# A change to a kernel

A Trainium2 kernel in Tile. Each change is traced through the code before it is run; then its result is given, and at the end why.

## The inputs

From the reference program:

~~~python
kernel_name = 'mk_cond_resid_d2_seqx_r4_1578d0'
~~~

The reference program's inputs, by name, type and shape:

~~~text
x: float32 [8, 256, 1024]
condB_coeff: float32 [8]
itok_B_0_23: int32 [8]
mask_Bx4096x4096_ik1: int32 [8, 1024, 1024]
L0_cond_W: float32 [1024, 1024]
L0_cond_b: float32 [1024]
L1_cond_W: float32 [1024, 1024]
L1_cond_b: float32 [1024]
L1_cond_lora_As: float32 [32, 1024, 16]
L1_cond_lora_Bs: float32 [32, 16, 1024]
~~~

## The kernel

This version passes the check below.

~~~python
from contextlib import ExitStack, nullcontext
from itertools import chain, islice
import concourse.bass as bass
import concourse.tile as tile
from concourse import mybir
from concourse._compat import with_exitstack
from concourse.masks import make_identity
F32 = mybir.dt.float32
I32 = mybir.dt.int32
AF = mybir.ActivationFunctionType
ALU = mybir.AluOpType
P = 128
OH = 512
CG = 2
OQ = 256
BY_HALF = 3
SEVEN = (3, 4, 5, 6, 7)
SCALING = 2.0
@with_exitstack
def kernel_body(
    ctx: ExitStack,
    tc: tile.TileContext,
    xT: bass.AP,
    coeff: bass.AP,
    itok: bass.AP,
    mask: bass.AP,
    w0T: bass.AP,
    b0: bass.AP,
    w1T: bass.AP,
    b1: bass.AP,
    lora_a: bass.AP,
    lora_b: bass.AP,
    outT: bass.AP,
):
    nc = tc.nc
    B, NG, _, _, T = xT.shape
    R = lora_b.shape[1]
    SLOTS = lora_b.shape[0]
    D = lora_b.shape[2]
    NC = D // P
    TPH = OH // P
    GB = 4
    NGROUP = B // GB
    S = 32
    const = ctx.enter_context(tc.tile_pool(name="const", bufs=1))
    mpool = ctx.enter_context(tc.tile_pool(name="mask", bufs=3))
    wpool = ctx.enter_context(tc.tile_pool(name="weff", bufs=3))
    xpool = ctx.enter_context(tc.tile_pool(name="x", bufs=2))
    ypool = ctx.enter_context(tc.tile_pool(name="y", bufs=1))
    tpool = ctx.enter_context(tc.tile_pool(name="T", bufs=6))
    spool = ctx.enter_context(tc.tile_pool(name="t", bufs=8))
    lpool = ctx.enter_context(tc.tile_pool(name="leaf", bufs=7))
    qpool = ctx.enter_context(tc.tile_pool(name="q", bufs=10))
    bpool = ctx.enter_context(tc.tile_pool(name="lb", bufs=1))
    dram = ctx.enter_context(tc.tile_pool(name="dram", bufs=1, space=bass.MemoryType.DRAM))
    psum = ctx.enter_context(tc.tile_pool(name="ps", bufs=8, space=bass.MemoryType.PSUM))
    c_row = const.tile([1, B], F32, tag="c_row", name="c_row")
    nc.scalar.dma_start(c_row, coeff)
    one_row = const.tile([1, P], F32, tag="one_row", name="one_row")
    nc.vector.memset(one_row, 1.0)
    h_sb = const.tile([P, T], F32, tag="h", name="h_sb")
    nc.vector.memset(h_sb, 0.0)
    idle_ps = psum.tile([P, T], F32, tag="ps", name="idle_ps")
    def idle(n: int):
        for _ in range(n):
            nc.tensor.matmul(idle_ps, lhsT=h_sb[:, :P], rhs=h_sb, start=True, stop=True)
    idle(1)
    c_ps = psum.tile([P, B], F32, tag="ps", name="c_ps")
    spread = nc.tensor.matmul(c_ps, lhsT=one_row, rhs=c_row, start=True, stop=True)
    with tc.issue_after(spread.ins):
        idle(3)
    two_c = const.tile([P, B], F32, tag="two_c", name="two_c")
    nc.vector.tensor_scalar_mul(two_c, c_ps, 2.0)
    neg_c = const.tile([P, B], F32, tag="neg_c", name="neg_c")
    nc.vector.tensor_scalar_mul(neg_c, c_ps, -1.0)
    itok_sb = const.tile([1, B], I32, tag="itok", name="itok_sb")
    b0_sb = const.tile([P, NC], F32, tag="b0", name="b0_sb")
    lb_pad = const.tile([P, D], F32, tag="lb", name="lb_pad")
    ones = const.tile([1, T], F32, tag="ones", name="ones")
    nc.gpsimd.memset(ones, 1.0)
    def begin_adapters(late):
        nc.vector.tensor_copy(lb_pad[:, :1], late)
        nc.vector.tensor_copy(h_sb[:, :1], late)
        nc.gpsimd.memset(lb_pad, 0.0)
        nc.gpsimd.memset(h_sb, 0.0)
        for i in range(GB):
            one = slice(i * S + R, i * S + R + 1)
            nc.gpsimd.dma_start(lb_pad[one, :], b1)
            nc.gpsimd.dma_start(h_sb[one, :], ones)
    ident = const.tile([P, P], F32, tag="ident", name="ident")
    make_identity(nc, ident)
    x_sb, m_sb, weff, raw, weff_at = {}, {}, {}, {}, {}
    anchors = {}
    w0_sb = const.tile([P, NC, D], F32, tag="w0", name="w0_sb")
    by_half = [(h, g) for h in range(2) for g in range(NG)]
    by_seven = [(0, 0), (0, 1), (0, 2), (0, 3), (1, 2), (1, 0), (1, 3), (1, 1)]
    pieces = [(0, None, c) for c in range(NC)]
    pieces += [(b, h, g) for b in range(1, B) for h, g in (by_seven if b in SEVEN else by_half)]
    def pair(name):
        return qpool.tile([P, 2, CG, OQ], F32, tag="q", name=name)
    def parts(k: int):
        return [slice(i, i + 1) for i in range(2)] if k < BY_HALF else [slice(0, 2)]
    def part(a, i: int):
        flat = a.rearrange("p i f -> (p i f)")
        return flat.rearrange("(i p f) -> i p f", i=2, p=P)[i]
    def w0_of(k: int):
        b, h, g = pieces[k]
        if b == 0:
            return w0_sb[:, g, :].rearrange("p (h o) -> p h o", h=2)
        return w0_sb[:, g * CG : (g + 1) * CG, h * OH : (h + 1) * OH]
    W1_ORDER = [
        (2 * i + u, 2 * j + v)
        for i, j in ((0, 0), (0, 1), (1, 1), (1, 0))
        for u in range(2)
        for v in range(2)
    ]
    def load(k: int):
        b, h, g = pieces[k]
        m_sb[k] = mpool.tile([P, 2, OH], I32, tag="m", name=f"m_{k}")
        last = (k + 1) % (GB * 2 * NG) == 0
        pairs = [(m_sb[k], mask[b, g if b == 0 else h * NG + g])]
        if b == 0:
            pairs.append((w0_of(k), w0T[g]))
        x_pair = g // CG if b == 0 and g % CG == 0 else g if h == 0 else None
        if x_pair is not None:
            x = x_sb[b, x_pair] = xpool.tile([P, CG, T], F32, tag=f"x{x_pair}", name=f"x_{b}_{x_pair}")
        if k < BY_HALF:
            for i in range(2):
                for t, a in pairs:
                    nc.sync.dma_start(t[:, i], part(a, i))
                if k == 0 and i == 0:
                    nc.scalar.dma_start(x[:, 0], part(xT[0, 0], 0))
                elif k == 0:
                    nc.sync.dma_start(x[:, 1], part(xT[0, 0], 1))
                elif x_pair is not None and i == 0:
                    nc.sync.dma_start(x, xT[b, x_pair])
        else:
            for t, a in pairs:
                sent = nc.sync.dma_start(t, a)
            if last:
                anchors["masks"] = sent
            if x_pair is not None:
                nc.sync.dma_start(x, xT[b, x_pair])
        if k == NG:
            nc.sync.dma_start(b0_sb, b0)
        if k == 2 * NG:
            nc.sync.dma_start(itok_sb, itok)
        for n, (q, r) in enumerate(W1_ORDER):
            if k == 0 and r % 2 == 0:
                two = pair(f"w1_{q}_{r // 2}")
                raw[q, r], raw[q, r + 1] = two[:, 0], two[:, 1]
            if k == 2 * NG + n // 2:
                nc.sync.dma_start(raw[q, r], w1T[q, r])
    def build(k: int):
        b, h, g = pieces[k]
        if k == 2 * NG:
            for c in range(NC):
                d = w0_sb[:, c, c * P : (c + 1) * P]
                with tc.issue_after(weff_at[k - 1].ins):
                    nc.vector.tensor_add(d, d, ident)
        if b not in SEVEN or (h == 0 and g < 3):
            pool, tag = wpool, "w"
        elif g >= NG // 2 or b < GB:
            pool, tag = tpool, "T"
        else:
            pool, tag = qpool, "q"
        w = pool.tile([P, CG, OH], F32, tag=tag, name=f"w_{k}")
        m = m_sb.pop(k)
        for i in parts(k):
            nc.scalar.activation(
                w[:, i], m[:, i], AF.Identity, bias=neg_c[:, b : b + 1], scale=two_c[:, b : b + 1]
            )
            weff_at[k] = nc.vector.tensor_add(w[:, i], w[:, i], w0_of(k)[:, i])
            anchors["weights"] = weff_at[k]
        weff[k] = w
    LOADS_AHEAD = 4
    BUILDS_AHEAD = 2
    n_pieces = len(pieces)
    def bank(name):
        return psum.tile([P, 2, T], F32, tag="ps", name=name)
    def first_layer(b: int, h: int, y, beside):
        ps = [bank(f"ps1_{b}_{h}_{i}") for i in range(TPH // 2)]
        for g in range(NG):
            k = (b * 2 + h) * NG + g
            if k + LOADS_AHEAD < n_pieces:
                load(k + LOADS_AHEAD)
            if k + BUILDS_AHEAD < n_pieces and pieces[k + BUILDS_AHEAD][0] not in SEVEN:
                build(k + BUILDS_AHEAD)
            w = weff.pop(k)
            for c in range(CG):
                for j in range(TPH):
                    first = g == 0 and c == 0
                    nc.tensor.matmul(
                        ps[j // 2][:, j % 2, :],
                        lhsT=w[:, c, j * P : (j + 1) * P],
                        rhs=x_sb[b, g][:, c, :],
                        start=first and j % 2 == 0,
                        stop=g == NG - 1 and c == CG - 1,
                        skip_group_check=True,
                    )
            beside(k)
        for j in range(TPH):
            ot = h * TPH + j
            nc.scalar.activation(
                y[:, j, :], ps[j // 2][:, j % 2, :], AF.Identity, bias=b0_sb[:, ot : ot + 1]
            )
    def first_batch(y, beside):
        ps = [bank(f"ps1_0_{i}") for i in range(NC // 2)]
        for c in range(NC):
            load(c + LOADS_AHEAD)
            build(c + BUILDS_AHEAD)
            w = weff.pop(c)
            for ot in range(NC):
                h, j = divmod(ot, TPH)
                nc.tensor.matmul(
                    ps[ot // 2][:, ot % 2, :],
                    lhsT=w[:, h, j * P : (j + 1) * P],
                    rhs=x_sb[0, c // CG][:, c % CG, :],
                    start=c == 0 and ot % 2 == 0,
                    stop=c == NC - 1,
                    skip_group_check=True,
                )
            beside(c)
        with tc.issue_after(weff_at[NC - 1 + BUILDS_AHEAD].ins):
            for ot in range(NC):
                h, j = divmod(ot, TPH)
                nc.vector.scalar_tensor_tensor(
                    y[h][:, j, :],
                    ps[ot // 2][:, ot % 2, :],
                    b0_sb[:, ot : ot + 1],
                    x_sb[0, ot // CG][:, ot % CG, :],
                    ALU.add,
                    ALU.add,
                )
    H = T // 2
    class Seven:
        def __init__(self, b: int):
            self.b = b
            self.w, self.t = {}, {}
            self.ps = {}
        def block(self, i, j, a):
            k = self.b * 2 * NG + pieces[self.b * 2 * NG : (self.b + 1) * 2 * NG].index(
                (self.b, i, 2 * j + a)
            )
            if k + LOADS_AHEAD < n_pieces:
                with behind("leaves"):
                    load(k + LOADS_AHEAD)
            build(k)
            self.w[f"a{i + 1}{j + 1}", a] = weff.pop(k)
        def weight_sum(self, n, op, x, y, a):
            if self.b < GB and n in ("s3", "s4"):
                s = self.w[x, a]
            elif self.b < GB and n == "s1" and a == 0:
                s = tpool.tile([P, CG, OH], F32, tag="T", name=f"{n}_{self.b}_{a}")
            else:
                s = qpool.tile([P, CG, OH], F32, tag="q", name=f"{n}_{self.b}_{a}")
            self.w[n, a] = s
            anchors["weights"] = op(s, self.w[x, a], self.w[y, a])
        def tokens(self, c, v):
            return x_sb[self.b, c][:, :, v * H : (v + 1) * H]
        def token_sum(self, n):
            t = self.t[n] = lpool.tile([P, TPH, H], F32, tag="l", name=f"{n}_{self.b}")
            for a in range(2):
                o = t[:, 2 * a : 2 * a + 2, :]
                x, y = {
                    "t1": lambda: (self.tokens(a, 1), self.tokens(a, 0)),
                    "t2": lambda: (self.tokens(2 + a, 1), self.t["t1"][:, 2 * a : 2 * a + 2, :]),
                    "t3": lambda: (self.tokens(2 + a, 1), self.tokens(a, 1)),
                    "t4": lambda: (self.tokens(2 + a, 0), self.t["t2"][:, 2 * a : 2 * a + 2, :]),
                }[n]()
                with behind("weights") if self.b < GB else nullcontext():
                    nc.vector.tensor_sub(o, x, y)
        def operands(self):
            add, sub = nc.vector.tensor_add, nc.vector.tensor_sub
            for j in range(2):
                for a in range(2):
                    self.block(0, j, a)
                    yield
            self.token_sum("t1")
            yield
            self.token_sum("t2")
            yield
            for a in range(2):
                self.block(1, 1, a)
                yield
                self.block(1, 0, a)
                yield
                self.weight_sum("s1", add, "a21", "a22", a)
                yield
                self.weight_sum("s2", sub, "s1", "a11", a)
                yield
            self.token_sum("t3")
            yield
            for a in range(2):
                self.weight_sum("s3", sub, "a11", "a21", a)
                yield
            for a in range(2):
                self.weight_sum("s4", sub, "a12", "s2", a)
                yield
            self.token_sum("t4")
            yield
        STEPS = 20
        def half(self, dest, left, right, a, first=False):
            if first and a == 0:
                self.ps[dest] = psum.tile([P, TPH, H], F32, tag="ps", name=f"{dest}7_{self.b}")
            ps, w = self.ps[dest], self.w[left, a]
            for c in range(CG):
                if isinstance(right, str):
                    r = self.t[right][:, 2 * a + c, :]
                else:
                    r = self.tokens(2 * right[0] + a, right[1])[:, c, :]
                for j in range(TPH):
                    anchors["products"] = nc.tensor.matmul(
                        ps[:, j, :],
                        lhsT=w[:, c, j * P : (j + 1) * P],
                        rhs=r,
                        start=first and a == 0 and c == 0 and j == 0,
                        stop=False,
                        skip_group_check=True,
                    )
        def out(self, i, v):
            return self.y[i][:, :, v * H : (v + 1) * H]
        def with_bias(self, i, v, ps):
            for j in range(TPH):
                ot = i * TPH + j
                nc.scalar.activation(
                    self.out(i, v)[:, j, :], ps[:, j, :], AF.Identity, bias=b0_sb[:, ot : ot + 1]
                )
        def add(self, i, v, ps):
            anchors["weights"] = nc.vector.tensor_add(self.out(i, v), ps, self.out(i, v))
        def products(self):
            ps = self.ps
            for a in range(2):
                self.half("X", "a11", (0, 0), a, first=True)
                yield
            self.with_bias(0, 0, ps["X"])
            for a in range(2):
                self.half("Y", "a12", (1, 0), a, first=True)
                yield
            with behind("weights") if self.b < GB else nullcontext():
                self.add(0, 0, ps["Y"])
            for a in range(2):
                self.half("X", "s2", "t2", a)
                yield
            self.with_bias(0, 1, ps["X"])
            for a in range(2):
                self.half("Z", "s1", "t1", a, first=True)
                yield
            self.with_bias(1, 1, ps["Z"])
            for a in range(2):
                self.half("X", "s3", "t3", a)
                yield
            self.add(1, 1, ps["X"])
            for a in range(2):
                self.half("Z", "s4", (1, 1), a)
                yield
            self.add(0, 1, ps["Z"])
            for a in range(2):
                self.half("X", "a22", "t4", a)
                yield
            self.with_bias(1, 0, ps["X"])
        HALVES = 14
    OPERANDS_AHEAD = 10
    FREE_OPERANDS = 7
    def behind(what: str):
        return tc.issue_after(anchors[what].ins) if what in anchors else nullcontext()
    class Sevens:
        def __init__(self, batches):
            self.batches = [Seven(b) for b in batches]
            self.operands = (None for batch in self.batches for _ in batch.operands())
            self.made = 0
        def begin(self, early: int):
            while self.made < early:
                with behind("layer"):
                    next(self.operands, None)
                self.made += 1
        def run(self, y, between):
            for i, batch in enumerate(self.batches):
                batch.y = y[batch.b % GB]
                between(batch.b)
                self.run_one(i, batch)
        def run_one(self, i, batch):
            products = batch.products()
            for n in range(Seven.HALVES):
                want = i * Seven.STEPS + n * Seven.STEPS // Seven.HALVES + OPERANDS_AHEAD
                while self.made < want:
                    with behind("turn") if self.made >= FREE_OPERANDS else nullcontext():
                        next(self.operands, None)
                    self.made += 1
                next(products)
            for _ in products:
                pass
    leaf_at = {}
    def keep(outer, inner, t):
        leaf_at[outer, inner] = dram.tile(
            [P, CG, OQ], F32, tag=f"{outer}{inner}", name=f"leaf_{outer}_{inner}"
        )
        nc.gpsimd.dma_start(leaf_at[outer, inner], t)
    later = []
    def combine_weights():
        quads = {
            f"A{i + 1}{j + 1}": {
                (u, v): raw[2 * i + u, 2 * j + v] for u in range(2) for v in range(2)
            }
            for i in range(2)
            for j in range(2)
        }
        def add_identity(blocks):
            for u in range(2):
                for c in range(CG):
                    d = blocks[u, u][:, c, c * P : (c + 1) * P]
                    nc.vector.tensor_add(d, d, ident)
                    yield
        def inner(name, blocks, own, place=None):
            a11, a12, a21, a22 = (blocks[u, v] for u in range(2) for v in range(2))
            s = {}
            for n in ("s1", "s2", "s3", "s4"):
                if place is None:
                    s[n] = lpool.tile([P, CG, OQ], F32, tag="l", name=f"{name}_{n}")
                else:
                    if n in ("s1", "s3"):
                        two = place(f"{name}_{n}")
                    s[n] = two[:, n in ("s2", "s4")]
                if n == "s1":
                    nc.vector.tensor_add(s[n], a21, a22)
                elif n == "s2":
                    nc.vector.tensor_sub(s[n], s["s1"], a11)
                elif n == "s3":
                    nc.vector.tensor_sub(s[n], a11, a21)
                else:
                    nc.vector.tensor_sub(s[n], a12, s["s2"])
                keep(name, n, s[n])
                yield
            for n, t in (("a11", a11), ("a12", a12), ("a22", a22)):
                if n in own:
                    keep(name, n, t)
        def two(name):
            return tpool.tile([P, 2, CG, OQ], F32, tag="T", name=name)
        def outer(name, op, x, y, out=None):
            if out is None:
                tiles = [two(f"{name}_{u}") for u in range(2)]
                out = {(u, v): tiles[u][:, v] for u in range(2) for v in range(2)}
            for uv in out:
                op(out[uv], x[uv], y[uv])
                yield
            quads[name] = out
        for i, j, name in ((0, 0, "A11"), (0, 1, "A12"), (1, 1, "A22")):
            for n, (u, v) in (("a11", (0, 0)), ("a12", (0, 1)), ("a22", (1, 1))):
                leaf_at[name, n] = w1T[2 * i + u, 2 * j + v]
        every = ("a11", "a12", "a22")
        yield from add_identity(quads["A11"])
        yield from inner("A11", quads["A11"], ("a11", "a22"))
        yield from inner("A12", quads["A12"], ())
        yield from add_identity(quads["A22"])
        yield from inner("A22", quads["A22"], ("a11", "a22"))
        yield from outer("S1", nc.vector.tensor_add, quads["A21"], quads["A22"])
        yield from inner("S1", quads["S1"], every)
        yield from outer("S2", nc.vector.tensor_sub, quads["S1"], quads["A11"])
        yield from inner("S2", quads["S2"], every)
        yield from outer("S4", nc.vector.tensor_sub, quads["A12"], quads["S2"], quads["A12"])
        def rest():
            yield from outer("S3", nc.vector.tensor_sub, quads["A11"], quads["A21"], quads["A21"])
            yield from inner("S4", quads["S4"], every, two)
            yield from inner("S3", quads["S3"], every, two)
        later.append(rest())
    la_of = {}
    def load_adapters(group: int, late):
        a = bpool.tile([P, GB, NC, R], F32, tag="la", name=f"la_{group}")
        nc.vector.tensor_copy(a[:, :, 0, 0], late.to_broadcast([P, GB]))
        if group:
            for i in range(GB):
                rows = slice(i * S, i * S + R)
                nc.vector.tensor_copy(lb_pad[rows, :1], late[rows])
        for i in range(GB):
            b = GB * group + i
            slot = nc.gpsimd.value_load(itok_sb[0:1, b : b + 1], min_val=0, max_val=SLOTS - 1)
            nc.gpsimd.dma_start(
                a[:, i].rearrange("p c r -> p (c r)"),
                lora_a[bass.ds(slot, 1)].rearrange("s p f -> (s p) f"),
            )
            nc.gpsimd.dma_start(
                lb_pad[i * S : i * S + R, :],
                lora_b[bass.ds(slot, 1)].rearrange("s r o -> (s r) o"),
            )
        la_of[group] = a
    class Right:
        def __init__(self, name, tiles):
            self.name = name
            self.b = {(u, v): tiles[v][:, 2 * u : 2 * u + 2, :] for u in range(2) for v in range(2)}
            self.t = {}
        def sums(self):
            b, t = self.b, self.t
            for n in ("t1", "t2", "t3", "t4"):
                t[n] = spool.tile([P, CG, T], F32, tag="t", name=f"{self.name}_{n}")
                if n == "t1":
                    nc.vector.tensor_sub(t[n], b[0, 1], b[0, 0])
                elif n == "t2":
                    nc.vector.tensor_sub(t[n], b[1, 1], t["t1"])
                elif n == "t3":
                    nc.vector.tensor_sub(t[n], b[1, 1], b[0, 1])
                else:
                    nc.vector.tensor_sub(t[n], b[1, 0], t["t2"])
                yield
    def second_layer(group: int, y, first, first_steps, second):
        a = la_of[group]
        halves = [[[y[2 * j + v][i] for v in range(2)] for j in range(2)] for i in range(2)]
        (b11, b12), (b21, b22) = halves
        left_leaf, right = {}, {}
        def load_leaves(name):
            for n in ("a11", "s1", "s2", "a12", "s3", "a22", "s4"):
                t = lpool.tile([P, CG, OQ], F32, tag="l", name=f"l{group}_{name}_{n}")
                anchors["leaves"] = nc.sync.dma_start(t, leaf_at[name, n])
                left_leaf[name, n] = t
        def big(name, x, y):
            tiles = []
            for v in range(2):
                t = tpool.tile([P, TPH, T], F32, tag="T", name=f"{name}_{group}_{v}")
                with behind("layer"):
                    nc.vector.tensor_sub(t, x[v], y[v])
                tiles.append(t)
            return tiles
        def product(ps, l, r, first=False, by_tile=False):
            order = [(c, j) for c in range(CG) for j in range(2)]
            if by_tile:
                order.sort(key=lambda cj: cj[1])
            with behind("products") if first else nullcontext():
                for c, j in order:
                    nc.tensor.matmul(
                        ps[:, j, :],
                        lhsT=l[:, c, j * P : (j + 1) * P],
                        rhs=r[:, c, :],
                        start=first and c == 0 and j == 0,
                        stop=False,
                        skip_group_check=True,
                    )
        def up(i, u, dest):
            ps = [bank(f"G{b}_{group}_{i}{u}") for b in range(GB)]
            for j in range(2):
                o = (2 * i + u) * OQ + j * P
                for b in range(GB):
                    rows = slice(b * S, (b + 1) * S)
                    nc.tensor.matmul(
                        ps[b][:, j, :],
                        lhsT=lb_pad[rows, o : o + P],
                        rhs=h_sb[rows, :],
                        start=j == 0,
                        stop=j == 1,
                        skip_group_check=True,
                    )
            for b in range(GB):
                nc.scalar.copy(dest[b // 2][u, b % 2], ps[b])
        def down():
            ph = bank(f"psh_{group}")
            for c in range(NC):
                for i in range(GB):
                    nc.tensor.matmul(
                        ph[i * S : i * S + R, 0, :],
                        lhsT=a[:, i, c, :],
                        rhs=y[i][c // TPH][:, c % TPH, :],
                        start=(c == 0),
                        stop=(c == NC - 1),
                    )
            for i in range(GB):
                rows = slice(i * S, i * S + R)
                nc.scalar.mul(h_sb[rows, :], ph[rows, 0, :], SCALING)
        banks = {}
        def begin(n, name, r):
            banks[n] = bank(f"X_{group}_{n}")
            product(banks[n], left_leaf[name, "a11"], r.b[0, 0], first=True)
        def read(out, ps, other=None):
            if other is None:
                return nc.scalar.copy(out, ps)
            own["reads"] = anchors["reads"] = nc.vector.tensor_add(out, ps, other)
            return anchors["reads"]
        def store(o, i, j, u, v, c=slice(0, CG), queue=nc.scalar):
            queue.dma_start(outT[GB * group + 2 * j + v, 2 * i + u][:, c], o)
        UV = [(0, 0), (0, 1), (1, 1), (1, 0)]
        def run(n, name, r, seed, out, dest=None, beside=None, early=None, mid=None, late=None, then=None):
            leaf = {k: left_leaf.pop((name, k)) for k in ("a11", "s1", "s2", "a12", "s3", "a22", "s4")}
            other = seed or {uv: None for uv in UV}
            beside = beside or iter(())
            X = banks.pop(n)
            def done(uv):
                if dest:
                    store(out[uv], *dest, *uv)
                if then:
                    then(uv)
            read(out[0, 0], X, other[0, 0])
            Z = bank(f"Z_{group}_{n}")
            product(Z, leaf["s1"], r.t["t1"], first=True)
            if early:
                early()
            product(X, leaf["s2"], r.t["t2"])
            next(beside, None)
            read(out[0, 1], X, other[0, 1])
            Y = bank(f"Y_{group}_{n}")
            product(Y, leaf["a12"], r.b[1, 0], first=True)
            read(out[0, 0], Y, out[0, 0])
            done((0, 0))
            if mid:
                mid()
            if n + 1 == len(plan):
                finish(X, Z, leaf, r, other, out, dest, beside, done)
                return
            product(X, leaf["s3"], r.t["t3"])
            next(beside, None)
            read(out[1, 1], X, other[1, 1])
            read(out[1, 1], Z, out[1, 1])
            done((1, 1))
            load_leaves(plan[n + 1])
            begin(n + 1, plan[n + 1], right[plan[n + 1]])
            next(beside, None)
            product(X, leaf["a22"], r.t["t4"])
            read(out[1, 0], X, other[1, 0])
            done((1, 0))
            next(beside, None)
            if late:
                late()
            product(Z, leaf["s4"], r.b[1, 1])
            read(out[0, 1], Z, out[0, 1])
            done((0, 1))
            for _ in beside:
                pass
        def finish(X, Z, leaf, r, other, out, dest, beside, done):
            read(out[1, 1], Z, other[1, 1])
            product(X, leaf["s3"], r.t["t3"])
            next(beside, None)
            anchors["turn"] = read(out[1, 1], X, out[1, 1])
            done((1, 1))
            product(Z, leaf["s4"], r.b[1, 1])
            for _ in beside:
                pass
            read(out[0, 1], Z, out[0, 1])
            done((0, 1))
            product(X, leaf["a22"], r.t["t4"], by_tile=True)
            for c in range(CG):
                read(out[1, 0][:, c], X[:, c], other[1, 0][:, c])
                store(out[1, 0][:, c], *dest, 1, 0, c, (nc.sync, nc.scalar)[c])
        def quads(name):
            two = [pair(f"{name}{u}_{group}") for u in range(2)]
            return {(u, v): two[u][:, v] for u, v in UV}
        def add(o, x):
            nc.vector.tensor_add(o, o, x)
        plan = ["A11", "A12", "S1", "S2", "S4", "S3", "A22"]
        right.update({"A11": first, "A12": second, "S4": Right(f"b22_{group}", b22)})
        big_t = {}
        def outer_sum(n, x, y, left):
            big_t[n] = big(f"T{n}", x, y)
            right[left] = Right(f"T{n}_{group}", big_t[n])
            yield
            yield
            yield from right[left].sums()
        def inner_sums(left):
            yield from right[left].sums()
        def ordered(steps):
            while True:
                with behind("reads" if "reads" in own else "layer"):
                    if next(steps, True):
                        return
                yield
        own = {}
        rest = ordered(chain(*later)) if group == 0 else iter(())
        with behind("masks"):
            load_leaves("A11")
        begin(0, "A11", first)
        for _ in ordered(first_steps):
            pass
        e1, c11, c12 = quads("e1"), quads("c11"), quads("c12")
        lower = (c11, c12)
        run(
            0, "A11", first, None, e1,
            beside=chain(ordered(second.sums()), outer_sum(1, b12, b11, "S1"), islice(rest, 4)),
            early=down,
            mid=lambda: up(0, 0, lower),
            late=lambda: up(0, 1, lower),
            then=lambda uv: add(c11[0, 0], e1[0, 0]) if uv == (1, 1) else None,
        )
        for uv in UV[1:]:
            add(c11[uv], e1[uv])
        run(
            1, "A12", second, c11, c11,
            dest=(0, 0),
            beside=chain(outer_sum(2, b22, big_t[1], "S2"), islice(rest, 4)),
        )
        e5 = quads("e5")
        run(
            2, "S1", right["S1"], None, e5,
            beside=chain(inner_sums("S4"), rest),
            then=lambda uv: add(c12[uv], e5[uv]),
        )
        run(
            3, "S2", right["S2"], e1, e1,
            beside=outer_sum(3, b22, b12, "S3"),
            then=lambda uv: add(c12[uv], e1[uv]),
        )
        c21, c22 = quads("c21"), quads("c22")
        upper = (c21, c22)
        run(
            4, "S4", right["S4"], c12, c12,
            dest=(0, 1),
            beside=outer_sum(4, b21, big_t[2], "A22"),
            mid=lambda: up(1, 0, upper),
            late=lambda: up(1, 1, upper),
        )
        def add_e5():
            for uv in UV:
                with behind("reads"):
                    add(c22[uv], e5[uv])
                yield
        run(5, "S3", right["S3"], e1, e1, beside=add_e5(), then=lambda uv: add(c21[uv], e1[uv]))
        def last_quarter():
            for u, v in UV:
                add(c22[u, v], e1[u, v])
                store(c22[u, v], 1, 1, u, v)
                yield
        run(6, "A22", right["A22"], c21, c21, dest=(1, 0), beside=last_quarter())
    for k in range(LOADS_AHEAD):
        load(k)
    warm = const.tile([1, 1], F32, tag="warm", name="warm")
    nc.scalar.activation(warm, one_row[:, :1], AF.Identity)
    for k in range(BUILDS_AHEAD):
        build(k)
    sums = iter(())
    def step(k: int):
        nonlocal sums
        if k == 2 * NG + 1:
            sums = combine_weights()
        with tc.issue_after(weff_at[min(k + BUILDS_AHEAD, max(weff_at))].ins):
            for _ in range(3):
                next(sums, None)
        if k >= 6 * NG - 2:
            sevens[0].begin(2 * (k - 6 * NG) + 5)
    sevens = {g: Sevens([b for b in SEVEN if b // GB == g]) for g in range(NGROUP)}
    for group in range(NGROUP):
        y = [
            [
                ypool.tile([P, TPH, T], F32, tag=f"y{i}{h}", name=f"y_{GB * group + i}_{h}")
                for h in range(2)
            ]
            for i in range(GB)
        ]
        first = Right(f"b11_{group}", [y[0][0], y[1][0]])
        second = Right(f"b21_{group}", [y[0][1], y[1][1]])
        first_steps = first.sums()
        def between(b):
            if b % GB == 2 and group:
                load_adapters(group, y[1][0][:, 0, :1])
            if b % GB == 3:
                next(first_steps)
                next(first_steps)
        if group == 0:
            first_batch(y[0], step)
            for b, h in ((1, 0), (1, 1), (2, 0), (2, 1)):
                first_layer(b, h, y[b][h], step)
            for _ in sums:
                pass
            late = y[2][1][:, 0, :1]
            begin_adapters(late)
            load_adapters(group, late)
        sevens[group].run(y, between)
        anchors["layer"] = anchors["weights"]
        if group + 1 < NGROUP:
            sevens[group + 1].begin(3)
        second_layer(group, y, first, first_steps, second)
def kernel(
    x,
    condB_coeff,
    itok_B_0_23,
    mask_Bx4096x4096_ik1,
    L0_cond_W,
    L0_cond_b,
    L1_cond_W,
    L1_cond_b,
    L1_cond_lora_As,
    L1_cond_lora_Bs,
):
    import concourse.bacc as bacc
    import numpy as np
    from concourse.bass_utils import run_bass_kernel_spmd
    def laid(a):
        return np.ascontiguousarray(a)
    x = np.asarray(x)
    B, T, D = x.shape
    NG = D // (CG * P)
    def pieces(a):
        lead = a.shape[:-2]
        n = len(lead)
        a = a.reshape(*lead, NG, CG, P, D // OH, OH)
        a = a.transpose(*range(n), n + 3, n, n + 2, n + 1, n + 4)
        return laid(a).reshape(*lead, -1, P, CG, OH)
    As = np.asarray(L1_cond_lora_As)
    slots, _, R = As.shape
    arrays = {
        "xT": laid(x.transpose(0, 2, 1).reshape(B, NG, CG, P, T).transpose(0, 1, 3, 2, 4)),
        "coeff": laid(np.asarray(condB_coeff).reshape(1, B)),
        "itok": laid(np.asarray(itok_B_0_23).reshape(1, B)),
        "mask": pieces(np.asarray(mask_Bx4096x4096_ik1)),
        "w0T": laid(np.asarray(L0_cond_W).T.reshape(D // P, P, 2, OH)),
        "b0": laid(np.asarray(L0_cond_b).reshape(D // P, P).T),
        "w1T": laid(
            np.asarray(L1_cond_W).reshape(NG, OQ, NG, CG, P).transpose(0, 2, 4, 3, 1)
        ),
        "b1": laid(np.asarray(L1_cond_b).reshape(1, D)),
        "lora_a": laid(
            As.reshape(slots, D // P, P, R).transpose(0, 2, 1, 3).reshape(slots, P, (D // P) * R)
        ),
        "lora_b": laid(np.asarray(L1_cond_lora_Bs)),
    }
    def by_part(a):
        a[:] = np.moveaxis(a, 1, 0).reshape(a.shape)
    arrays["mask"][0] = np.asarray(mask_Bx4096x4096_ik1)[0].reshape(D // P, P, 2, OH)
    for k in range(BY_HALF):
        by_part(arrays["mask"][0, k])
        by_part(arrays["w0T"][k])
    by_part(arrays["xT"][0, 0])
    nc = bacc.Bacc("TRN2", target_bir_lowering=False, num_devices=1)
    args = [
        nc.dram_tensor(name, a.shape, mybir.dt.from_np(a.dtype), kind="ExternalInput").ap()
        for name, a in arrays.items()
    ]
    outT = nc.dram_tensor("outT", (B, NG, P, CG, T), F32, kind="ExternalOutput").ap()
    with tile.TileContext(nc) as tc:
        kernel_body(tc, *args, outT)
    r = run_bass_kernel_spmd(nc, [arrays], core_ids=[0])
    outT = np.asarray(r.results[0]["outT"]).transpose(0, 1, 3, 2, 4).reshape(B, D, T)
    return laid(outT.transpose(0, 2, 1))
~~~

## The check

Each version is built for the chip and then run in the instruction-level simulator with its race detector on. The run must end, and the outputs must be finite and agree with the reference within bounds. A version can fail by a data race, a semaphore race, a deadlock, NaN or inf, wrong values, a read of memory that it has not written, or a refusal by the build. The simulator fills memory that was never written with NaN and refuses most reads of bytes that still belong to an earlier tile. Tile gives a tile its slot at its first write; tiles of one tag take their slots in the order in which the code first writes them, while other ready work may be reordered; a deadlock over slots is found when the kernel is built. The race detector takes semaphore waits and drains, with what follows from them, as order. Queue order serves between TensorE's matmuls and transposes, except in the row-tile case below; on another engine it does not order a compute instruction's write after an earlier compute instruction's read, whatever the distance. It also counts as data races, when nothing orders them, two engines on one PSUM bank and 32-partition quadrant, reads included; two matmuls from different row tiles of one tiling mode into one bank and quadrant; and two Pool instructions in which different Q7 cores both read or both write the same 16 partitions, the cores being counted from each operand's start partition. A wait on an engine's compute instruction covers its earlier compute instructions. Most reads of SBUF or PSUM bytes last written under another tensor's name are refused, padding included.

## Change 1, to the kernel above

~~~diff
--- before.py
+++ after.py
@@ -43,8 +43,7 @@
     NGROUP = B // GB
     S = 32
     const = ctx.enter_context(tc.tile_pool(name="const", bufs=1))
-    mpool = ctx.enter_context(tc.tile_pool(name="mask", bufs=3))
-    wpool = ctx.enter_context(tc.tile_pool(name="weff", bufs=3))
+    wpool = ctx.enter_context(tc.tile_pool(name="weff", bufs=6))
     xpool = ctx.enter_context(tc.tile_pool(name="x", bufs=2))
     ypool = ctx.enter_context(tc.tile_pool(name="y", bufs=1))
     tpool = ctx.enter_context(tc.tile_pool(name="T", bufs=6))
@@ -89,7 +88,7 @@
             nc.gpsimd.dma_start(h_sb[one, :], ones)
     ident = const.tile([P, P], F32, tag="ident", name="ident")
     make_identity(nc, ident)
-    x_sb, m_sb, weff, raw, weff_at = {}, {}, {}, {}, {}
+    x_sb, weff, raw, weff_at = {}, {}, {}, {}
     anchors = {}
     w0_sb = const.tile([P, NC, D], F32, tag="w0", name="w0_sb")
     by_half = [(h, g) for h in range(2) for g in range(NG)]
@@ -116,9 +115,15 @@
     ]
     def load(k: int):
         b, h, g = pieces[k]
-        m_sb[k] = mpool.tile([P, 2, OH], I32, tag="m", name=f"m_{k}")
+        if b in SEVEN and k % (2 * NG) >= 6:
+            pool, tag = qpool, "q"
+        elif b in SEVEN and b % 2:
+            pool, tag = tpool, "T"
+        else:
+            pool, tag = wpool, "w"
+        weff[k] = pool.tile([P, CG, OH], F32, tag=tag, name=f"w_{k}")
         last = (k + 1) % (GB * 2 * NG) == 0
-        pairs = [(m_sb[k], mask[b, g if b == 0 else h * NG + g])]
+        pairs = [(weff[k].bitcast(I32), mask[b, g if b == 0 else h * NG + g])]
         if b == 0:
             pairs.append((w0_of(k), w0T[g]))
         x_pair = g // CG if b == 0 and g % CG == 0 else g if h == 0 else None
@@ -158,21 +163,20 @@
                 d = w0_sb[:, c, c * P : (c + 1) * P]
                 with tc.issue_after(weff_at[k - 1].ins):
                     nc.vector.tensor_add(d, d, ident)
-        if b not in SEVEN or (h == 0 and g < 3):
-            pool, tag = wpool, "w"
-        elif g >= NG // 2 or b < GB:
-            pool, tag = tpool, "T"
-        else:
-            pool, tag = qpool, "q"
-        w = pool.tile([P, CG, OH], F32, tag=tag, name=f"w_{k}")
-        m = m_sb.pop(k)
+        w = weff[k]
+        m = w.bitcast(I32)
         for i in parts(k):
             nc.scalar.activation(
                 w[:, i], m[:, i], AF.Identity, bias=neg_c[:, b : b + 1], scale=two_c[:, b : b + 1]
             )
             weff_at[k] = nc.vector.tensor_add(w[:, i], w[:, i], w0_of(k)[:, i])
             anchors["weights"] = weff_at[k]
-        weff[k] = w
+    loaded = 0
+    def load_to(n: int):
+        nonlocal loaded
+        while loaded < min(n, n_pieces):
+            load(loaded)
+            loaded += 1
     LOADS_AHEAD = 4
     BUILDS_AHEAD = 2
     n_pieces = len(pieces)
@@ -182,8 +186,8 @@
         ps = [bank(f"ps1_{b}_{h}_{i}") for i in range(TPH // 2)]
         for g in range(NG):
             k = (b * 2 + h) * NG + g
-            if k + LOADS_AHEAD < n_pieces:
-                load(k + LOADS_AHEAD)
+            n = k + LOADS_AHEAD + 1
+            load_to(min(n + max(0, n - (GB - 1) * 2 * NG), GB * 2 * NG))
             if k + BUILDS_AHEAD < n_pieces and pieces[k + BUILDS_AHEAD][0] not in SEVEN:
                 build(k + BUILDS_AHEAD)
             w = weff.pop(k)
@@ -207,7 +211,7 @@
     def first_batch(y, beside):
         ps = [bank(f"ps1_0_{i}") for i in range(NC // 2)]
         for c in range(NC):
-            load(c + LOADS_AHEAD)
+            load_to(c + LOADS_AHEAD + 1)
             build(c + BUILDS_AHEAD)
             w = weff.pop(c)
             for ot in range(NC):
@@ -233,25 +237,25 @@
                     ALU.add,
                 )
     H = T // 2
+    SEVEN_AHEAD = 6
+    limit = n_pieces
     class Seven:
         def __init__(self, b: int):
             self.b = b
             self.w, self.t = {}, {}
             self.ps = {}
+            self.mid = lambda: None
         def block(self, i, j, a):
             k = self.b * 2 * NG + pieces[self.b * 2 * NG : (self.b + 1) * 2 * NG].index(
                 (self.b, i, 2 * j + a)
             )
-            if k + LOADS_AHEAD < n_pieces:
-                with behind("leaves"):
-                    load(k + LOADS_AHEAD)
+            with behind("leaves"):
+                load_to(min(k + SEVEN_AHEAD, limit))
             build(k)
             self.w[f"a{i + 1}{j + 1}", a] = weff.pop(k)
         def weight_sum(self, n, op, x, y, a):
             if self.b < GB and n in ("s3", "s4"):
                 s = self.w[x, a]
-            elif self.b < GB and n == "s1" and a == 0:
-                s = tpool.tile([P, CG, OH], F32, tag="T", name=f"{n}_{self.b}_{a}")
             else:
                 s = qpool.tile([P, CG, OH], F32, tag="q", name=f"{n}_{self.b}_{a}")
             self.w[n, a] = s
@@ -347,6 +351,7 @@
                 self.half("Z", "s1", "t1", a, first=True)
                 yield
             self.with_bias(1, 1, ps["Z"])
+            self.mid()
             for a in range(2):
                 self.half("X", "s3", "t3", a)
                 yield
@@ -396,7 +401,7 @@
             [P, CG, OQ], F32, tag=f"{outer}{inner}", name=f"leaf_{outer}_{inner}"
         )
         nc.gpsimd.dma_start(leaf_at[outer, inner], t)
-    later = []
+    later = {}
     def combine_weights():
         quads = {
             f"A{i + 1}{j + 1}": {
@@ -411,16 +416,11 @@
                     d = blocks[u, u][:, c, c * P : (c + 1) * P]
                     nc.vector.tensor_add(d, d, ident)
                     yield
-        def inner(name, blocks, own, place=None):
+        def inner(name, blocks, own):
             a11, a12, a21, a22 = (blocks[u, v] for u in range(2) for v in range(2))
             s = {}
             for n in ("s1", "s2", "s3", "s4"):
-                if place is None:
-                    s[n] = lpool.tile([P, CG, OQ], F32, tag="l", name=f"{name}_{n}")
-                else:
-                    if n in ("s1", "s3"):
-                        two = place(f"{name}_{n}")
-                    s[n] = two[:, n in ("s2", "s4")]
+                s[n] = lpool.tile([P, CG, OQ], F32, tag="l", name=f"{name}_{n}")
                 if n == "s1":
                     nc.vector.tensor_add(s[n], a21, a22)
                 elif n == "s2":
@@ -434,16 +434,33 @@
             for n, t in (("a11", a11), ("a12", a12), ("a22", a22)):
                 if n in own:
                     keep(name, n, t)
+        def inner_in_place(name, blocks, own):
+            a11, a12, a21, a22 = (blocks[u, v] for u in range(2) for v in range(2))
+            for n, t in (("a11", a11), ("a12", a12), ("a22", a22)):
+                if n in own:
+                    keep(name, n, t)
+            yield
+            for n, op, o, x, y in (
+                ("s1", nc.vector.tensor_add, a22, a21, a22),
+                ("s3", nc.vector.tensor_sub, a21, a11, a21),
+                ("s2", nc.vector.tensor_sub, a11, a22, a11),
+                ("s4", nc.vector.tensor_sub, a12, a12, a11),
+            ):
+                op(o, x, y)
+                keep(name, n, o)
+                yield
         def two(name):
-            return tpool.tile([P, 2, CG, OQ], F32, tag="T", name=name)
-        def outer(name, op, x, y, out=None):
-            if out is None:
-                tiles = [two(f"{name}_{u}") for u in range(2)]
-                out = {(u, v): tiles[u][:, v] for u in range(2) for v in range(2)}
+            tiles = [pair(f"{name}_{u}") for u in range(2)]
+            return {(u, v): tiles[u][:, v] for u in range(2) for v in range(2)}
+        def outer(name, op, x, y, out):
             for uv in out:
                 op(out[uv], x[uv], y[uv])
                 yield
             quads[name] = out
+        def again(i, j, out):
+            for (u, v), t in out.items():
+                at = leaf_at.get((f"A{i + 1}{j + 1}", f"a{u + 1}{v + 1}"), w1T[2 * i + u, 2 * j + v])
+                nc.gpsimd.dma_start(t, at)
         for i, j, name in ((0, 0, "A11"), (0, 1, "A12"), (1, 1, "A22")):
             for n, (u, v) in (("a11", (0, 0)), ("a12", (0, 1)), ("a22", (1, 1))):
                 leaf_at[name, n] = w1T[2 * i + u, 2 * j + v]
@@ -452,17 +469,28 @@
         yield from inner("A11", quads["A11"], ("a11", "a22"))
         yield from inner("A12", quads["A12"], ())
         yield from add_identity(quads["A22"])
-        yield from inner("A22", quads["A22"], ("a11", "a22"))
-        yield from outer("S1", nc.vector.tensor_add, quads["A21"], quads["A22"])
+        for n, uv in (("a11", (0, 0)), ("a22", (1, 1))):
+            keep("A22", n, quads["A22"][uv])
+        yield from outer("S1", nc.vector.tensor_add, quads["A21"], quads["A22"], two("S1"))
         yield from inner("S1", quads["S1"], every)
-        yield from outer("S2", nc.vector.tensor_sub, quads["S1"], quads["A11"])
-        yield from inner("S2", quads["S2"], every)
+        yield from outer("S2", nc.vector.tensor_sub, quads["S1"], quads["A11"], quads["A11"])
         yield from outer("S4", nc.vector.tensor_sub, quads["A12"], quads["S2"], quads["A12"])
-        def rest():
-            yield from outer("S3", nc.vector.tensor_sub, quads["A11"], quads["A21"], quads["A21"])
-            yield from inner("S4", quads["S4"], every, two)
-            yield from inner("S3", quads["S3"], every, two)
-        later.append(rest())
+        def s3():
+            a11, a21 = two("A11"), two("A21")
+            again(0, 0, a11)
+            again(1, 0, a21)
+            yield
+            yield from outer("S3", nc.vector.tensor_sub, a11, a21, a21)
+            yield from inner_in_place("S3", a21, every)
+        def a22():
+            tiles = [wpool.tile([P, 2, CG, OQ], F32, tag="w", name=f"A22_{u}") for u in range(2)]
+            out = {(u, v): tiles[u][:, v] for u in range(2) for v in range(2)}
+            again(1, 1, out)
+            yield from inner_in_place("A22", out, ())
+        later["S2"] = inner_in_place("S2", quads["S2"], every)
+        later["S4"] = inner_in_place("S4", quads["S4"], every)
+        later["S3"] = s3()
+        later["A22"] = a22()
     la_of = {}
     def load_adapters(group: int, late):
         a = bpool.tile([P, GB, NC, R], F32, tag="la", name=f"la_{group}")
@@ -659,17 +687,18 @@
                         return
                 yield
         own = {}
-        rest = ordered(chain(*later)) if group == 0 else iter(())
+        left = {n: ordered(later.get(n, iter(())) if group == 0 else iter(())) for n in plan}
         with behind("masks"):
             load_leaves("A11")
         begin(0, "A11", first)
-        for _ in ordered(first_steps):
+        for _ in chain(ordered(first_steps), left["S2"], left["A22"]):
             pass
+        t1 = outer_sum(1, b12, b11, "S1")
         e1, c11, c12 = quads("e1"), quads("c11"), quads("c12")
         lower = (c11, c12)
         run(
             0, "A11", first, None, e1,
-            beside=chain(ordered(second.sums()), outer_sum(1, b12, b11, "S1"), islice(rest, 4)),
+            beside=chain(ordered(second.sums()), left["S4"], islice(t1, 2)),
             early=down,
             mid=lambda: up(0, 0, lower),
             late=lambda: up(0, 1, lower),
@@ -677,15 +706,16 @@
         )
         for uv in UV[1:]:
             add(c11[uv], e1[uv])
+        t2 = outer_sum(2, b22, big_t[1], "S2")
         run(
             1, "A12", second, c11, c11,
             dest=(0, 0),
-            beside=chain(outer_sum(2, b22, big_t[1], "S2"), islice(rest, 4)),
+            beside=chain(t1, islice(left["S3"], 1), t2),
         )
         e5 = quads("e5")
         run(
             2, "S1", right["S1"], None, e5,
-            beside=chain(inner_sums("S4"), rest),
+            beside=chain(inner_sums("S4"), left["S3"]),
             then=lambda uv: add(c12[uv], e5[uv]),
         )
         run(
@@ -708,14 +738,16 @@
                     add(c22[uv], e5[uv])
                 yield
         run(5, "S3", right["S3"], e1, e1, beside=add_e5(), then=lambda uv: add(c21[uv], e1[uv]))
+        if group + 1 < NGROUP:
+            with behind("leaves"):
+                load_to((group + 1) * GB * 2 * NG + 6)
         def last_quarter():
             for u, v in UV:
                 add(c22[u, v], e1[u, v])
                 store(c22[u, v], 1, 1, u, v)
                 yield
         run(6, "A22", right["A22"], c21, c21, dest=(1, 0), beside=last_quarter())
-    for k in range(LOADS_AHEAD):
-        load(k)
+    load_to(LOADS_AHEAD)
     warm = const.tile([1, 1], F32, tag="warm", name="warm")
     nc.scalar.activation(warm, one_row[:, :1], AF.Identity)
     for k in range(BUILDS_AHEAD):
@@ -728,8 +760,8 @@
         with tc.issue_after(weff_at[min(k + BUILDS_AHEAD, max(weff_at))].ins):
             for _ in range(3):
                 next(sums, None)
-        if k >= 6 * NG - 2:
-            sevens[0].begin(2 * (k - 6 * NG) + 5)
+        if k >= 5 * NG:
+            sevens[0].begin((1, 2, 4, 6)[k - 5 * NG])
     sevens = {g: Sevens([b for b in SEVEN if b // GB == g]) for g in range(NGROUP)}
     for group in range(NGROUP):
         y = [
@@ -754,13 +786,19 @@
                 first_layer(b, h, y[b][h], step)
             for _ in sums:
                 pass
-            late = y[2][1][:, 0, :1]
-            begin_adapters(late)
-            load_adapters(group, late)
+            def mid(late=y[GB - 1][1][:, 0, H : H + 1]):
+                with behind("weights"):
+                    begin_adapters(late)
+                    load_adapters(0, late)
+                for n in ("S2", "A22", "S4"):
+                    next(later[n])
+            sevens[0].batches[-1].mid = mid
         sevens[group].run(y, between)
         anchors["layer"] = anchors["weights"]
         if group + 1 < NGROUP:
+            limit = loaded + 4
             sevens[group + 1].begin(3)
+            limit = n_pieces
         second_layer(group, y, first, first_steps, second)
 def kernel(
     x,
~~~

### Trace

**Step 1. Hunks in order.**
- `mpool` goes; `wpool` (tag "w") grows from 3 to 6 buffers of 4 KiB, so the sum is unchanged.
- `m_sb` goes. `load(k)` writes the mask into `weff[k].bitcast(I32)`, taking a slot of tag "w", "T" or "q".
- `build(k)` converts in place. `load_to(n)` loads all indices below n.
- `first_layer` and `first_batch` use `load_to`; `Seven.block` uses `load_to(min(k + SEVEN_AHEAD, limit))`; s1 moves to "q"; a `mid` hook is added.
- `combine_weights`: S2 and S4 overwrite A11 and A12; S1 takes "q" pairs; `s3()` reloads into "q", `a22()` into two "w" tiles.
- `second_layer` drains these generators at new places and adds a `load_to` before the last product.
- `step` begins the sevens from k = 20; `mid` starts the adapters and three generators; `limit` is set around `begin(3)`.

**Step 2. Shapes.** NG = 4, NC = 8, GB = 4, B = 8, 64 pieces, 8 per batch. T = 256, as `bank` fills a 2 KiB bank. A "w" tile is 2·512·4 = 4 KiB; `[P, 2, CG, OQ]` is also 4 KiB.

**Step 3. Is the in-place conversion legal?** ScalarE reads `m[:, i]` as int32 and writes fp32 to the same addresses, element for element and of equal width. VectorE then adds w0. The tile is the same under a bitcast, so the DMA's bytes are those read. `load(k)` precedes `build(k)`: the first two builds follow `load_to(4)`, and later `load_to(k + 5)` precedes `build(k + 2)`. No fault here.

**Step 4. Tag "w" through batches 0 to 2.** At trip c, tiles c to c+4 are loaded, five live against six slots. Middle trip k = 12: `n = 17`, loads through 16, live 12..16. At k = 19: n = 24, loads through 23. These fit, and each tile is released by its matmuls.

**Step 5. Tag "q" in `combine_weights`: does S1 find room?** Eight raw pairs are written by loads 8..15. `sums` begins at k = 9 with three nexts a trip. The yields are 4 identity + 4 + 4 + 4 identity + 4 (S1) + 4 + 4 (S2) + 4 (S4) = 32, so it ends by k = 19. S1's two pairs make ten. Afterwards A21, A22 and S1 are dead, and S2 and S4 hold four. Batch 3 then needs w_30, w_31, two s1 and two s2: six. Ten of ten fits, because s3 and s4 go in place (`s = self.w[x, a]`).

**Step 6. Loads of batch 3.** At k = 20 `begin(1)` runs block 24 and `load_to(30)`: indices 24..29 go to "T" (b = 3 is odd), six of six slots. At k = 21 the second block gives `load_to(31)`, and at k = 22 and 23 blocks 26 and 27 give 32 and 33. So w_32 (b = 4, even, 32 % 8 = 0) takes a "w" slot in batch 2, after w_23 in write order; the older w tiles have been consumed. This closes too.

**Step 7. How many "w" tiles of batch 4 are loaded before `mid`?** The order of `by_seven` matches the block order, so the last block of batch 3 is index 7, k = 31. `load_to(min(31 + 6, 64))` is `load_to(37)`, so indices up to 36 are loaded. Indices 32..36 have k % 8 = 0..4 and b % 2 = 0, hence `pool, tag = wpool, "w"`: five live tiles.
That last block is operand 4 + 2 + 4 + 2 = 12. In `run_one`, `want = n*20//14 + 10` is 12 at n = 2. `mid` is reached when `next(products)` runs after halves X, X, Y, Y, X, X, Z, Z, at n = 8. So the writes of w_32..w_36 come first in the code.

**Step 8. What does `mid` write?** `next(later["A22"])` enters `a22()`: `tiles = [wpool.tile(... tag="w", name=f"A22_{u}") for u in range(2)]`, then `again(1, 1, out)` issues four Pool-queue DMAs, two into A22_0 and two into A22_1. Neither tile exists earlier. With w_32..w_36 in five slots, A22_0 takes the sixth and A22_1 is the seventh. Slots are taken at first write in code order, so A22_1 must have a slot released by w_32..w_36 or A22_0.

**Step 9. Can A22_0 be released first?** `inner_in_place("A22", out, ())` computes `s1`: a22 = a21 + a22, where both operands (1,0) and (1,1) lie in A22_1. Next is s3: a21 = a11 - a21, which reads a11 in A22_0 and a21 in A22_1. Then s2 and s4 use a11 and a12 of A22_0. Every later use of A22_0 shares a tile or follows a result of A22_1, so A22_0 cannot be freed before A22_1 is written.

**Step 10. Can w_32 be released first?** w_32 is batch 4's a11, a = 0. Its readers include `half("X", "a11", ...)` into PSUM tile X7_4, and the s2 and s3 sums. X7_4 has tag "ps" and is first written in `sevens[1].run`, after `second_layer(0)`. All "ps" tiles of that layer must be first written before it. One is `Z_0_6`, written by `product(Z, leaf["s1"], ...)` for plan entry "A22". That leaf is loaded from `leaf_at["A22", "s1"]`, which `keep` writes from the sum of step 9. That sum needs A22_1. The other four, w_33..w_36, are likewise operands of batch 4's products (a11 a = 1, a12, a22), whose banks are first written no earlier than X7_4.
The cycle: A22_1 waits for a "w" release, the release for batch 4 products, those for the "ps" order behind Z_0_6, that for A22's s1, and that for A22_1.

**Step 11. Is the count of step 7 robust?** `limit` is `n_pieces` until after `sevens[group].run`, so it does not cap the loads at 36 or below. `first_layer`'s cap of 32 binds only its own call. `sevens[1].begin(3)` then calls for `load_to(38)`, adding w_37, an eighth "w" tile; that worsens it.

**Step 12. Remaining places.** `inner_in_place` for S3: s2 = s1 - a11 reads the new a22, and s3 has read a11 before s2 overwrites it; the `keep` of a11 precedes, and Tile orders the overwrite. The reload `again` reads the kept diagonals with identity for A11 and A22, since `leaf_at.get` finds the kept tile. Values look right. `plan` is assigned before `left` uses it.

**Step 13. Weighing.** No race, bad operand or wrong value was found. The slot cycle on tag "w", six slots for w_32..w_36 plus A22_0 and A22_1, follows from the code's write order on every schedule. The forecast is a deadlock over slots, found while the kernel is built.

Verdict before the run: it deadlocks (chance of passing: 7 in 100).

### Result

The version deadlocked.

~~~text
DeadlockException: Deadlock detected!
Tile A22_1_843 (needed by I-846, InstDMACopy from kernel.py::463) is waiting for a slot of tag 'w' of pool 'weff' (bufs=6); all of that tag's slots are held by A22_0_842, w_32_630, w_33_658, w_34_664, w_35_683, w_36_697.
Tile e50_0_1210 (needed by I-1212, InstTensorCopy from kernel.py::600) is waiting for a slot of tag 'q' of pool 'q' (bufs=10); all of that tag's slots are held by A11_0_1186, A11_1_1187, A21_0_1188, A21_1_1189, c120_0_971, c121_0_972, e10_0_967, e11_0_968, w_38_912, w_39_916.
Tile T3_0_t3_1362 (needed by I-1363, InstTensorTensor from kernel.py::528) is waiting for a slot of tag 't' of pool 't' (bufs=8); all of that tag's slots are held by T1_0_t2_1146, T1_0_t3_1170, T1_0_t4_1178, T3_0_t1_1346, T3_0_t2_1354, b22_0_t2_1236, b22_0_t3_1260, b22_0_t4_1268.
Tile G2_0_10_1394 (needed by I-1398, InstMatmult from kernel.py::570) is waiting for a slot of tag 'ps' of pool 'ps' (bufs=8); all of that tag's slots are held by G0_0_10_1392, G1_0_10_1393, X_0_2_1165, X_0_4_1341, Y_0_2_1225, Y_0_4_1385, Z_0_2_1213, Z_0_4_1371.
Tile l0_S4_s4_1339 (needed by I-1340, InstDMACopy from kernel.py::540) is waiting for a slot of tag 'l' of pool 'leaf' (bufs=7); all of that tag's slots are held by l0_S1_a22_1161, l0_S1_s2_1155, l0_S1_s3_1159, l0_S1_s4_1163, l0_S4_a22_1337, l0_S4_s2_1331, l0_S4_s3_1335.
If the tiles on a line above must be live at the same time, raise bufs= for their tag or give some of them another tag.
  line 860, in kernel: with tile.TileContext(nc) as tc:
~~~

## Trying a fix

Steps 7 to 11 found this: w_32..w_36 and A22_0_842 fill tag 'w' and A22_1_843 waits. `limit = n_pieces` leaves the loads uncapped. The same overrun puts w_38_912 and w_39_916 on 'q' ahead of e50_0_1210. Batch 4's loads must wait for `limit = loaded + 4`.

~~~diff
--- before.py
+++ after.py
@@ -239,5 +239,5 @@
     H = T // 2
     SEVEN_AHEAD = 6
-    limit = n_pieces
+    limit = GB * 2 * NG
     class Seven:
         def __init__(self, b: int):
~~~

Batch 3 now stops at 32 pieces, so `limit = loaded + 4` is 36: w_32..w_35 and two A22 tiles fill six 'w' slots. w_36 and w_37 come after A22 is drained. On 'q', e1, c11, c12, A11 and A21 make ten, and e5 reuses c11's two. The risk is a count hidden later, in c21 and c22 or in batch 4's sums on 'q'; recounting gives ten for each, with no slack, so passing is likely. Chance of passing: 84 in 100.

The patched version passed the check.

The run confirms that the cap admits both A22 tiles and clears the later lines; the patched version was not run on a chip. It cures the fault and keeps the change. It gives up loading batch 4 during batch 3's run. The cause's "must wait for `limit = loaded + 4`" is too strong: w_32 to w_35 could come earlier if `begin(3)` were still held at 36, since they and the A22 tiles fill six slots.

## Why change 1 failed

A slot goes to a tile at its first write, in code order within a tag, as the check's statement says; when a tag is full, a newcomer needs some holder whose last use does not depend on it. Before the change, a load took a mask slot of its own pool, weight tiles were allotted in `build`, and the late sums took their tiles from tag "T", so loading ahead could not fill "w".

The q shortage comes from the same look-ahead: a loaded batch 4 tile keeps its slot through `second_layer`. `begin(3)` reached `load_to(40)`, so pieces 38 and 39 left e5 short. The A11 pair is freed only by sums that `ordered` puts behind reads of e5, so that wait could not end either. The t, ps and l lines are likely knock-on stalls.

On a chip. The build stops while the instructions are being ordered, so no program exists and nothing reaches a chip.

The trace in hindsight. The forecast was right, by the true cause. Steps 7 and 8 decided it, and their count holds. Step 6 is false in "at k = 22 and 23 blocks 26 and 27": `(1, 2, 4, 6)` makes `begin(4)` run both blocks at k = 22, while `begin(6)` at k = 23 runs only t1 and t2. So w_32 is loaded at k = 22, and the finding stands. Step 11 stops at `load_to(38)`, two pieces short of where `begin(3)` ends. The trace never counts tag "q" in `second_layer`, so it missed that shortage. The failing build ran none of the values that step 12 judged right; the patched version keeps those lines and its outputs agreed with the reference.

To carry over. When loads write straight into a shared tag and their look-ahead can cross into the next group, count the tiles already first-written at each point where another user of that tag starts. Where they leave no free slot, check that one of the holders can be released without the newcomer.
